# A change to a kernel

A Trainium2 kernel in raw Bass. Each change is traced through the code before it is run; then its result is given, and at the end why.

## The inputs

The reference program's inputs, by name, type and shape:

~~~text
L0_attn_hidden: float32 [4, 512, 256]
L0_attn_time_decay: float32 [256]
L0_attn_time_first: float32 [256]
L0_attn_time_mix_key: float32 [1, 1, 256]
L0_attn_time_mix_value: float32 [1, 1, 256]
L0_attn_time_mix_receptance: float32 [1, 1, 256]
L0_attn_Wk: float32 [256, 256]
L0_attn_Wv: float32 [256, 256]
L0_attn_Wr: float32 [256, 256]
L0_attn_Wo: float32 [256, 256]
L0_ffn_w_router: float32 [16, 256]
L0_ffn_w_gate: float32 [16, 256, 256]
L0_ffn_w_up: float32 [16, 256, 256]
L0_ffn_w_down: float32 [16, 256, 256]
~~~

## The kernel

This version passes the check below. Parts that the changes do not touch are left out, as marked.

~~~python
import concourse.bass as bass
from concourse import mybir
from contextlib import ExitStack
BATCH, SEQ, D = 4, 512, 256
E, TOPK = 16, 4
P = 128
C = D // P
TOK = BATCH * SEQ
T = TOK // P
TB = SEQ // P
ROWS = TOK * TOPK
OUTER = 4
# ... lines 13 to 15 left out
NP = NEED + 2 * BLOCKS
NT = 2 * NP
# ... lines 18 to 21 left out
def rwkv_times_moe(nc, x_in, vec_in, wkT_in, wvT_in, wrT_in, woT_in, wrouT_in, wg_in, wu_in, wd_in, out):
    f32, i32 = mybir.dt.float32, mybir.dt.int32
    f16 = mybir.dt.float16
    ALU = mybir.AluOpType
    ACT = mybir.ActivationFunctionType
    X = mybir.AxisListType.X
# ... lines 28 to 35 left out
    with ctx:
        def sb(name, shape, dt=f32):
            return ctx.enter_context(nc.sbuf_tensor(name, shape, dt))
        def sem(name):
            return ctx.enter_context(nc.semaphore(name))
        wbig = sb("wbig", [P, 3 * C * E * D])
        wgu = wbig[:, 0:2 * C * E * D].rearrange("p (e c n) -> p e c n", c=C, e=E)
        wdn = wbig[:, 2 * C * E * D:].rearrange("p (c e n) -> p c e n", c=C, e=E)
        kT = sb("kT", [P, C, TOK])
        vT = sb("vT", [P, C, TOK])
        rT = sb("rT", [P, C, TOK])
        woT = sb("woT", [P, C, D])
        ident = sb("ident", [P, P])
        vec = sb("vec", [P, 5 * C])
        decay = sb("decay", [P, C])
        tok_idx = sb("tok_idx", [P, NT + 2], i32)
        dst_idx = sb("dst_idx", [P, NT], i32)
        tile_expert = sb("tile_expert", [1, NT], i32)
        used = sb("used", [1, 4], i32)
        slot_done = sb("slot_done", [1, 2 * (TOPK - 1)], i32)
# ... lines 56 to 77 stand in the diff
        hT = carve(2 * 2 * D).rearrange("p (b j c t) -> p b j c t", b=2, j=2, c=C)
        ysb = carve(2 * 2 * D).rearrange("p (b j n) -> p b j n", b=2, j=2)
        mrun = carve(SEQ + 1)
# ... lines 81 to 83 left out
        ta = carve(SEQ)
        tb = carve(SEQ)
        xg_late = carve(2 * 2 * D).rearrange("p (b j n) -> p b j n", b=2, j=2)
# ... lines 87 to 100 stand in the diff
                return v
            names = "abc"[:len(shape)]
            return v.rearrange(f"p ({' '.join(names)}) -> p {' '.join(names)}", **dict(zip(names, shape)))
        stats = scratch(T, 6)
        mv = scratch(T, 2)
# ... lines 106 to 142 stand in the diff
        xre = [kT[:, n % C, (n // C) * SEQ:(n // C + 1) * SEQ].rearrange("p (t n) -> p t n", n=D) for n in range(T // 2)]
        ps = ctx.enter_context(nc.psum_tensor("ps", [P, 8, 512], f32))
        B_XT, B_G, B_HT, B_Y, B_R = 0, 1, 5, 6, 7
        XN_BANK = [(B_XT, B_Y), (B_HT, B_G + 3)]
# ... lines 147 to 173 stand in the diff
        ended_ready, ended_psum, experts_ready = sem("ended_ready"), sem("ended_psum"), sem("experts_ready")
        index_ready, dst_ready = sem("index_ready"), sem("dst_ready")
        pool_turn = sem("pool_turn")
        gi_ready, si_ready, ei_ready = sem("gi_ready"), sem("si_ready"), sem("ei_ready")
        xg_in = [sem(f"xg_in{i}") for i in range(XG)]
        y_out = [sem(f"y_out{i}") for i in range(2)]
        xt_psum, xt_ready = sem("xt_psum"), sem("xt_ready")
        gu_psum, sg_ready, h_ready = sem("gu_psum"), sem("sg_ready"), sem("h_ready")
        ht_psum, ht_ready = sem("ht_psum"), sem("ht_ready")
        y_psum, y_ready = sem("y_psum"), sem("y_ready")
        args_ready, exps_ready = sem("args_ready"), sem("exps_ready")
        wkv_ready = sem("wkv_ready")
        dve_step, pool_step = sem("dve_step"), sem("pool_step")
        y_in = [sem(f"y_in{i}") for i in range(TOPK - 1)]
        y_last_in = [sem(f"y_last_in{i}") for i in range(T // 2)]
        xre_in = sem("xre_in")
        acc_ready, silu_ready, s_psum, ffn_times_s, res_ready = (
            sem("acc_ready"), sem("silu_ready"), sem("s_psum"), sem("ffn_times_s"), sem("res_ready"))
        out_stored = sem("out_stored")
        def wait(eng, s, value):
            if not isinstance(value, int) or value > 0:
                eng.wait_ge(s, value)
# ... lines 196 to 205 left out
        def _(sp):
            for b in range(BATCH):
# ... lines 208 to 229 stand in the diff
                    sp.dma_start(xre[n], out_order(x_in)[:, 2 * n:2 * n + 2, :]).then_inc(xre_in, 16)
            for b in range(BATCH - 1):
# ... lines 232 to 236 left out
            for s in range(TOPK - 1):
                if s == TOPK - 2:
                    reload(BATCH - 1)
                for par in range(2):
                    sp.wait_ge(y_out[par], counts[2 * s + par])
                sp.dma_start(y4[:, :, s, :], y_v[:, :, s, :]).then_inc(y_in[s], 16)
            sp.wait_ge(y_psum, pairs)
            for i in range(2):
                sp.wait_ge(y_out[i], scattered)
            for n in range(T // 2):
                sp.dma_start(y4[:, 2 * n:2 * n + 2, TOPK - 1, :], y_v[:, 2 * n:2 * n + 2, TOPK - 1, :]).then_inc(y_last_in[n], 16)
            for n in range(T // 2):
                sp.wait_ge(res_ready, n + 1)
                sp.dma_start(out_v[:, 2 * n:2 * n + 2, :], acc[:, 2 * n:2 * n + 2, :]).then_inc(out_stored, 16)
            sp.wait_ge(out_stored, 16 * (T // 2))
        @block.gpsimd
        def _(pool):
            done = [0]
            def link(ins):
                done[0] += 1
                ins.then_inc(pool_step, 1)
                pool.wait_ge(pool_step, done[0])
            link(pool.memset(ident[:, :], 0.0))
            pool.affine_select(out=ident[:, :], in_=ident[:, :], compare_op=ALU.not_equal, fill=1.0,
                               base=0, pattern=[[-1, P]], channel_multiplier=1).then_inc(consts, 1)
            pool.memset(mhalf, -0.5).then_inc(consts, 1)
            link(pool.memset(keep, 1.0))
# ... lines 264 to 273 stand in the diff
                          allow_small_or_imprecise_dtypes=True).then_inc(consts, 1)
            pool.wait_ge(consts, N_CONSTS)
            for b in range(BATCH):
                t = slice(b * TB, (b + 1) * TB)
# ... lines 278 to 321 stand in the diff
                    pool.sem_inc(pool_turn, 1)
            def gather_indices(o, half):
                for b in range(XG):
                    if half == 1:
                        wait_alone(xg_in[b], 32 * (2 * o))
                    else:
# ... lines 328 to 334 stand in the diff
                        wait_alone(y_out[par], 16 * (PAIRS * o) if half == 1 else 16 * (PAIRS * o - PAIRS // 2))
                pool.tensor_copy(s_idx[:, PAIRS * half:PAIRS * (half + 1)],
                                 dst_idx[:, bass.ds(2 * PAIRS * o + PAIRS * half, PAIRS)]).then_inc(si_ready, 1)
                wait_alone(si_ready, 2 * o + half + 1)
            def gather(i, par, idx, n):
                wait_alone(xt_psum, i - XG + 1)
                for j in range(2):
                    pool.indirect_dma_start(out=xg[par][:, j, :], out_offset=None, in_=xn_rows,
                                            in_offset=bass.IndirectOffsetOnAxis(ap=idx[:, n + j:n + j + 1], axis=0)
                                            ).then_inc(xg_in[par], 16)
# ... lines 345 to 351 left out
            def step(o):
                for u in range(PAIRS):
                    i = o * PAIRS + u
                    if u == 2:
                        gather_indices(o, 1)
                    if u == 6:
# ... lines 358 to 364 stand in the diff
                        scatter_indices(o, 0)
                    if u == 7:
                        scatter_indices(o, 1)
                    if u >= LAG:
# ... lines 369 to 375 stand in the diff
            gather(NEED, NEED % XG, tok_idx, 2 * NEED)
            scatter(NEED - LAG, 0, dst_idx, 2 * (NEED - LAG))
# ... lines 378 to 382 left out
            pool.tensor_copy(e_idx[:, :], dst_idx[:, bass.ds(2 * last, 2 * (LAG - 1))]).then_inc(ei_ready, 1)
# ... lines 384 to 388 left out
            for n in BACK:
                tt = slice(2 * n, 2 * n + 2)
                pool.wait_ge(scaled_ready, n - BACK[0] + 1)
                add(n, y4[:, tt, 0, :], y4[:, tt, 1, :], half_ready)
            for n in BACK:
                tt = slice(2 * n, 2 * n + 2)
# ... lines 395 to 402 left out
        def _(act):
            for dst, src in ((vec[:, :], vec_in), (wrou[:, :, :], wrouT_in.rearrange("(c p) n -> p c n", p=P))):
                act.dma_start(dst, src).then_inc(route_in, 16)
            for w, src in enumerate((wkT_in, wvT_in, wrT_in)):
                act.dma_start(wT[w], src.rearrange("(c p) n -> p c n", p=P)).then_inc(proj_in, 16)
# ... lines 408 to 437 stand in the diff
                        n = (b * 3 + w) * C + c
                        act.wait_ge(proj_psum, n + 1)
                        dst = (kT, vT, rT)[w][:, c, b * SEQ:(b + 1) * SEQ]
                        src = ps[:, B_G + n % 4, :]
                        if w == 2 and n < 3 * C:
                            act.wait_ge(xn_stored, 16 * BATCH)
                        if w == 2:
# ... lines 445 to 452 stand in the diff
                nc.scalar.copy(xTg[:, par].rearrange("p j c t -> p (j c t)"), ps[:, B_XT, :]).then_inc(xt_ready, 1)
            def silu(i, par):
                act.wait_ge(gu_psum, i + 1)
                wait(act, h_ready, i - 1)
                nc.scalar.activation(sg[:, par], ps[:, B_G + 2 * par:B_G + 2 * par + 2, 0:D], ACT.Silu).then_inc(sg_ready, 1)
            def evac_y(i, par, before):
                act.wait_ge(y_psum, i + 1)
                wait(act, y_out[par], 16 * before)
                nc.scalar.copy(ysb[:, par].rearrange("p j n -> p (j n)"), ps[:, B_Y, :]).then_inc(y_ready, 1)
# ... lines 462 to 493 left out
            for n in range(T // 2):
                act.wait_ge(acc_ready, n + 1)
                tt = slice(2 * n, 2 * n + 2)
                nc.scalar.activation(acc[:, tt, :], acc[:, tt, :], ACT.Silu).then_inc(silu_ready, 1)
        @block.tensor
        def _(pe):
            def product(dst, lhsT, rhs):
                for c in range(C):
# ... lines 502 to 552 stand in the diff
            placed = [0]
            def place_rows(tiles):
                for t in range(placed[0], placed[0] + tiles):
                    pe.wait_ge(ohA_ready, t + 1)
                    pe.wait_ge(ohB_ready, t + 1)
                    for s in range(TOPK):
                        ins = nc.tensor.matmul(table[1 - s // 2], ohB[:, t % RING, s], ohA[:, t % RING, s],
# ... lines 560 to 570 stand in the diff
                wait(pe, xt_ready, i)
                for j in range(2):
# ... lines 573 to 579 left out
            def transpose_h(i, par):
                pe.wait_ge(h_ready, i + 1)
                wait(pe, ht_ready, i)
# ... lines 583 to 596 left out
            def pair(i, u, first=None):
# ... lines 598 to 602 left out
                wait(pe, h_ready, i - 1)
# ... lines 604 to 606 left out
                else:
                    before = experts_of(i - 1)
                    transpose_h(i - 1, 1 - par)
                gate_up(par, 1, now[1]).then_inc(gu_psum, 1)
                if not first:
                    down(i - 1, 1 - par, before)
            def step(o):
# ... lines 614 to 620 stand in the diff
            transpose_x(0, 0)
            pe.wait_ge(wgu_in, 16 * 4)
            pe.wait_ge(proj_out, BATCH * 3 * C)
# ... lines 624 to 633 left out
            pe.wait_ge(wkv_ready, C * BATCH)
# ... lines 635 to 647 left out
        def _(dve):
            V = nc.vector
            base, done = [0], [0]
            def link(ins):
                done[0] += 1
                ins.then_inc(dve_step, 1)
                dve.wait_ge(dve_step, base[0] + done[0])
# ... lines 655 to 660 stand in the diff
                    for t in range(b * TB, (b + 1) * TB):
                        ins = V.bn_stats(stats[:, t, :], x_sb[:, t, :])
# ... lines 663 to 666 left out
                if 0 < b <= 2:
# ... lines 668 to 670 left out
                    V.scalar_tensor_tensor(out=nbias[:, t], in0=mv[:, t, 0], scalar=-1.0, in1=rstd[:, t],
                                           op0=ALU.mult, op1=ALU.mult).then_inc(nbias_ready, 1)
            for b in (2, 3):
                dve.wait_ge(var_ready, b + 1)
                dve.wait_ge(rstd_ready, b + 1)
# ... lines 676 to 739 stand in the diff
                link(V.reciprocal(rinv, rsum))
                V.tensor_tensor(eq4, by_slot(slot), srow.unsqueeze(1).unsqueeze(3).to_broadcast([P, T, TOPK, E]), ALU.is_equal)
# ... lines 742 to 747 left out
                link(V.tensor_tensor(late4, eq4, by_slot(coef), ALU.mult))
                V.tensor_reduce(coef4[:, :, :], late4, X, ALU.add).then_inc(weights_ready, 1)
# ... lines 750 to 758 stand in the diff
                V.tensor_scalar(used[:, 1:2], used[:, 2:3], 1 - LAG, None, ALU.add)
                V.tensor_scalar(used[:, 3:4], used[:, 2:3], 4, None, ALU.logical_shift_left).then_inc(slots_known, 1)
# ... lines 761 to 763 left out
                    V.tensor_scalar(slot_done.rearrange("p (s a) -> p a s", a=2)[:, par, :], endp[:, par, :], 5, None,
                                    ALU.logical_shift_left).then_inc(slots_known, 1)
# ... lines 766 to 784 stand in the diff
                    ins = V.tensor_scalar(ohB[:, t % RING, s], iota16, prow[:, t, s:s + 1], val[:, 1 - s % 2, t:t + 1],
                                          ALU.is_equal, ALU.mult)
                ins.then_inc(ohA_ready, 1)
            dve.wait_ge(oh_used, T)
            V.memset(tok_idx[:, NT:], 0)
# ... lines 790 to 807 stand in the diff
                V.tensor_copy(hT[:, par].rearrange("p j c t -> p (j c t)"), ps[:, B_HT, :]).then_inc(ht_ready, 1)
            def hidden(i, par):
                dve.wait_ge(sg_ready, i + 1)
                wait(dve, ht_psum, i - 1)
                V.tensor_tensor(hid[:, par], sg[:, par], ps[:, B_G + 2 * par:B_G + 2 * par + 2, D:2 * D], ALU.mult).then_inc(h_ready, 1)
# ... lines 813 to 896 left out
            def gated(n):
                tt = slice(2 * n, 2 * n + 2)
# ... lines 899 to 931 left out
~~~

## The check

Each version is built for the chip and then run in the instruction-level simulator with its race detector on. The run must end, and the outputs must be finite and agree with the reference within bounds. A version can fail by a data race, a semaphore race, a deadlock, NaN or inf, wrong values, a read of memory that it has not written, or a refusal by the build. The simulator fills memory that was never written with NaN and refuses most reads of bytes that still belong to an earlier tile. The race detector takes semaphore waits and drains, with what follows from them, as order. Queue order serves between TensorE's matmuls and transposes, except in the row-tile case below; on another engine it does not order a compute instruction's write after an earlier compute instruction's read, whatever the distance. It also counts as data races, when nothing orders them, two engines on one PSUM bank and 32-partition quadrant, reads included; two matmuls from different row tiles of one tiling mode into one bank and quadrant; and two Pool instructions in which different Q7 cores both read or both write the same 16 partitions, the cores being counted from each operand's start partition. A wait on an engine's compute instruction covers its earlier compute instructions. Most reads of SBUF or PSUM bytes last written under another tensor's name are refused, padding included.

## Change 1, to the kernel above

~~~diff
--- before.py
+++ after.py
@@ -56,22 +56,21 @@
         coef4 = sb("coef4", [P, T, TOPK])
         XG = 4
         LAG = 6
-        xg_own = sb("xg", [P, 2, 2, D])
         g_idx = sb("g_idx", [P, 2 * PAIRS], i32)
         s_idx = sb("s_idx", [P, 2 * PAIRS], i32)
         e_idx = sb("e_idx", [P, 2 * (LAG - 1)], i32)
         XNT = C * BATCH * (SEQ + 1)
         MIXN = C * SEQ
-        arena = sb("arena", [P, XNT + 5 * MIXN + 3 * C * D])
+        arena = sb("arena", [P, XNT + 6 * MIXN + 3 * C * D])
         at = [0]
         def carve(n):
             at[0] += n
             return arena[:, at[0] - n:at[0]]
         xnT = carve(XNT).rearrange("p (c b s) -> p c b s", c=C, b=BATCH)
-        diff = [carve(MIXN).rearrange("p (c s) -> p c s", c=C) for _ in range(2)]
-        mix = [carve(MIXN).rearrange("p (c s) -> p c s", c=C) for _ in range(3)]
+        mix = [[carve(MIXN).rearrange("p (c s) -> p c s", c=C) for _ in range(3)] for _ in range(2)]
         wT = [carve(C * D).rearrange("p (c n) -> p c n", c=C) for _ in range(3)]
         at[0] = 0
+        xg_own = carve(2 * 2 * D).rearrange("p (b j n) -> p b j n", b=2, j=2)
         xTg = carve(2 * 2 * D).rearrange("p (b j c t) -> p b j c t", b=2, j=2, c=C)
         sg = carve(2 * 2 * D).rearrange("p (b j n) -> p b j n", b=2, j=2)
         hid = carve(2 * 2 * D).rearrange("p (b j n) -> p b j n", b=2, j=2)
@@ -87,14 +86,15 @@
         xg = [xg_own[:, 0], xg_own[:, 1], xg_late[:, 0], xg_late[:, 1]]
         wrou = sb("wrou", [P, C, E])
         x_sb = rT[:, :, :].rearrange("p c (t n) -> p (c t) n", n=D)
-        EARLY, LATE = 16, 7
-        wdn_flat = wbig[:, 2 * C * E * D:]
-        scr_at, scr_end = [C * E * D - (EARLY + LATE) * D], [C * E * D - LATE * D]
+        SCR = 16
+        late = sb("late", [P, 7 * D])
+        lgT = vT[0:E, 1, :].rearrange("e (b s) -> e b s", b=BATCH)
+        scr_of, scr_at, scr_end = [wbig[:, 2 * C * E * D:]], [C * E * D - SCR * D], [C * E * D]
         def scratch(*shape):
             n = 1
             for s in shape:
                 n *= s
-            v = wdn_flat[:, scr_at[0]:scr_at[0] + n]
+            v = scr_of[0][:, scr_at[0]:scr_at[0] + n]
             scr_at[0] += n
             assert scr_at[0] <= scr_end[0]
             if len(shape) == 1:
@@ -106,37 +106,38 @@
         veps, rstd, nbias = (scratch(T) for _ in range(3))
         mhalf = scratch(TB)
         cgt = scratch(T)
-        gt, eq, pre, pos = (scratch(T, E) for _ in range(4))
-        incl, sel_by_e = (scratch(E, T) for _ in range(2))
+        gt, eq, pre, pos, lg = (scratch(T, E) for _ in range(5))
         ntile, base_row, ones16 = (scratch(E) for _ in range(3))
         ntilei = scratch(E).bitcast(i32)
         m8, k8 = (scratch(T, 8) for _ in range(2))
-        posi, ptilei, prowi = (scratch(T, TOPK).bitcast(i32) for _ in range(3))
-        before, ones = scratch(P), scratch(P)
-        tdiag, tcol, ended = scratch(E)[0:E], scratch(1)[0:E], scratch(NT)[0:E]
-        scr_at[0], scr_end[0] = C * E * D - LATE * D, C * E * D
-        prob, sel, slot, keep, z = (scratch(T, E) for _ in range(5))
+        ntr = scratch(E).bitcast(i32)
+        posi, prowi = (scratch(T, TOPK).bitcast(i32) for _ in range(2))
+        before, ones = (scratch(P // 2).bitcast(f16) for _ in range(2))
+        tdiag, tcol, ended = scratch(E)[0:E], scratch(1)[0:E], scratch(NT // 2).bitcast(f16)[0:E]
+        scr_of[0], scr_at[0], scr_end[0] = late, 0, 7 * D
+        prob, slot, keep, z = (scratch(T, E) for _ in range(4))
+        sel_flat = scratch(T * E // 2).bitcast(f16)
+        sel = sel_flat.rearrange("p (t e) -> p t e", t=T)
         rsum, rinv, wsum, winv = (scratch(T) for _ in range(4))
         ptile, prow = scratch(T * TOPK // 2).bitcast(f16), scratch(T, TOPK)
         val = scratch(2, T)
         iota_row = scratch(P)
         iota16 = scratch(P // 2).bitcast(f16)
+        iota_rows16 = scratch(NT // 2).bitcast(f16)
+        unmix = scratch(3 * C)
         srow = scratch(TOPK)
         padv = scratch(1)
         padt = scratch(NT)
         endi, endp = scratch(TOPK)[0:1].bitcast(i32), scratch(2, TOPK - 1)[0:1].bitcast(i32)
         tend = scratch(E)
         dve_slots = lambda t: 2 + t % 2
-        RING = 8
+        RING = 4
         ohA = sb("ohA", [P, RING, TOPK, NT], f16)
         ohB = sb("ohB", [P, RING, TOPK, P], f16)
-        assert RING * TOPK * P == 2 * 2 * T * TOPK * E
-        late_prod = ohB[:, :, :, :].rearrange("p r s n -> p (r s n)").bitcast(f32)[:, 0:T * TOPK * E].rearrange("p (t n) -> p t n", t=T)
-        eqs = ohB[:, :, :, :].rearrange("p r s n -> p (r s n)").bitcast(f32)[:, T * TOPK * E:].rearrange("p (t n) -> p t n", t=T)
-        wsel = ohA[:, :, :, :].rearrange("p r s n -> p (r s n)").bitcast(f32)[:, 0:T * E].rearrange("p (t n) -> p t n", t=T)
-        coef = ohA[:, :, :, :].rearrange("p r s n -> p (r s n)").bitcast(f32)[:, T * E:2 * T * E].rearrange("p (t n) -> p t n", t=T)
-        after_ohA = ohA[:, :, :, :].rearrange("p r s n -> p (r s n)").bitcast(f32)[:, 2 * T * E:]
-        signed, token, odd, high = (after_ohA[:, n * NT:(n + 1) * NT] for n in range(4))
+        late_prod, eqs = (mix[0][w].rearrange("p c (u n) -> p (c u) n", n=TOPK * E) for w in range(2))
+        wsel, coef = (mix[0][2][:, 0, n * T * E:(n + 1) * T * E].rearrange("p (t n) -> p t n", t=T) for n in range(2))
+        flat_ohA = ohA[:, :, :, :].rearrange("p r s n -> p (r s n)").bitcast(f32)
+        signed, token, odd, high = (flat_ohA[:, n * NT:(n + 1) * NT] for n in range(4))
         y4 = wbig[:, 0:T * TOPK * D].rearrange("p (s t n) -> p t s n", t=T, s=TOPK)
         acc = wbig[:, T * TOPK * D:T * (TOPK + 1) * D].rearrange("p (t n) -> p t n", t=T)
         assert (TOPK - 1) * T * D <= (E - TOPK + 1) * 2 * C * D and T * TOPK * D <= 2 * C * E * D
@@ -147,27 +148,28 @@
         S_BANK = [B_G, B_G + 1, B_G + 2, B_G + 3, B_R, B_XT, B_HT, B_Y]
         FRONT, BACK = range(5), range(5, T // 2)
         logits = ps[:, B_R, 0:T * E].rearrange("p (t e) -> p t e", t=T)
-        prefix = ps[:, B_Y, 0:T * E].rearrange("p (t e) -> p t e", t=T)
-        totals = ps[:, B_Y, T * E:(T + 1) * E]
+        LG_BANK = [B_G, B_G + 1, B_G, B_G + 2]
+        prefix = ps[:, B_Y, 0:(T + 1) * E].rearrange("p (t e) -> p t e", t=T + 1)
+        totals = prefix[:, T, :]
         table = [ps[:, B_HT, 0:NT], ps[:, B_XT, 0:NT]]
         x_in_s = [sem(f"x_in{b}") for b in range(BATCH)]
         route_in, proj_in, wo_in = sem("route_in"), sem("proj_in"), sem("wo_in")
         wgu_in, wdn_in = sem("wgu_in"), sem("wdn_in")
         xn_stored = sem("xn_stored")
         consts = sem("consts")
-        N_CONSTS = 12
+        N_CONSTS = 13
         var_ready, rstd_ready, nbias_ready = sem("var_ready"), sem("rstd_ready"), sem("nbias_ready")
-        rmul_ready, rmix_ready = sem("rmul_ready"), sem("rmix_ready")
-        vmul_ready, vmix_ready = sem("vmul_ready"), sem("vmix_ready")
+        lg_psum, lg_ready, lg_copied = sem("lg_psum"), sem("lg_ready"), sem("lg_copied")
+        unmix_ready, shift_ready = sem("unmix_ready"), sem("shift_ready")
         scaled_ready, half_ready, back_ready = sem("scaled_ready"), sem("half_ready"), sem("back_ready")
         xn_ready = [sem(f"xn_ready{b}") for b in range(BATCH)]
         xnt_psum, xnt_ready = sem("xnt_psum"), sem("xnt_ready")
         zcol = sem("zcol")
-        diff_ready, mix_ready = sem("diff_ready"), sem("mix_ready")
+        mix_ready = sem("mix_ready")
         decay_ready = sem("decay_ready")
         proj_psum, proj_out = sem("proj_psum"), sem("proj_out")
         logits_ready, z_ready, ez_ready = sem("logits_ready"), sem("z_ready"), sem("ez_ready")
-        sel_ready, incl_ready, count_ready = sem("sel_ready"), sem("incl_ready"), sem("count_ready")
+        sel_ready, count_ready = sem("sel_ready"), sem("count_ready")
         digits_ready = sem("digits_ready")
         ohA_ready, ohB_ready, oh_used = sem("ohA_ready"), sem("ohB_ready"), sem("oh_used")
         slots_known, weights_ready = sem("slots_known"), sem("weights_ready")
@@ -208,22 +210,18 @@
                 sp.dma_start(x_sb[:, b * TB:(b + 1) * TB, :], x_v[:, b]).then_inc(x_in_s[b], 16)
             sp.dma_start(woT[:, :, :], woT_in.rearrange("(c p) n -> p c n", p=P)).then_inc(wo_in, 16)
             for b in range(BATCH):
-                sp.wait_ge(xn_ready[b], 1)
+                sp.wait_ge(xn_ready[b], TB)
                 sp.dma_start(xn_v[:, b], x_sb[:, b * TB:(b + 1) * TB, :]).then_inc(xn_stored, 16)
             for half, src in ((0, wg_in), (1, wu_in)):
                 for c in range(C):
                     sp.dma_start(wgu[:, :, c, half * D:(half + 1) * D],
                                  src.rearrange("e (c p) n -> c p e n", p=P)[c]).then_inc(wgu_in, 16)
             wd_v = wd_in.rearrange("e (c p) n -> c p e n", p=P)
-            early_e = C * E - EARLY - LATE
-            sp.dma_start(wdn[:, 0, 0:early_e], wd_v[0][:, 0:early_e]).then_inc(wdn_in, 16)
+            assert SCR == E
+            sp.dma_start(wdn[:, 0], wd_v[0]).then_inc(wdn_in, 16)
             sp.wait_ge(experts_ready, 1)
-            sp.dma_start(wdn[:, 0, early_e:], wd_v[0][:, early_e:]).then_inc(wdn_in, 16)
-            sp.dma_start(wdn[:, 1, 0:E - LATE], wd_v[1][:, 0:E - LATE]).then_inc(wdn_in, 16)
-            sp.wait_ge(index_ready, 1)
+            sp.dma_start(wdn[:, 1], wd_v[1]).then_inc(wdn_in, 16)
             sp.wait_ge(slots_known, 3)
-            sp.wait_ge(weights_ready, 1)
-            sp.dma_start(wdn[:, 1, E - LATE:], wd_v[1][:, E - LATE:]).then_inc(wdn_in, 16)
             def reload(b):
                 sp.wait_ge(wkv_ready, C * (b + 1))
                 for n in range(C * b, C * (b + 1)):
@@ -264,10 +262,11 @@
             pool.memset(keep[:, :, 0:1], 0.0).then_inc(consts, 1)
             pool.memset(ones, 1.0).then_inc(consts, 1)
             pool.memset(ones16, 1.0).then_inc(consts, 1)
-            link(pool.memset(before, -1.0))
-            pool.affine_select(out=before, in_=before, compare_op=ALU.is_ge, fill=0.0,
-                               base=0, pattern=[[-1, P]], channel_multiplier=1).then_inc(consts, 1)
+            link(pool.memset(before, 1.0))
+            pool.affine_select(out=before, in_=before, compare_op=ALU.is_gt, fill=0.0,
+                               base=0, pattern=[[1, P]], channel_multiplier=-1).then_inc(consts, 1)
             for dst, pattern, base, chan in ((iota_row, [[1, P]], 0, 0), (iota16, [[1, P]], 0, 0),
+                                             (iota_rows16, [[P, NT]], 0, 0),
                                              (srow, [[1, TOPK]], 1, 0), (padv, [[1, 1]], ROWS + 1, 1),
                                              (val[:, 0, :], [[P, T]], 1, 1), (val[:, 1, :], [[-P, T]], -1, -1)):
                 pool.iota(dst, pattern, base=base, channel_multiplier=chan,
@@ -278,44 +277,17 @@
                 pool.wait_ge(var_ready, b + 1)
                 link(pool.tensor_scalar(veps[:, t], mv[:, t, 1], LN_EPS, None, ALU.add))
                 pool.tensor_tensor(rstd[:, t], veps[:, t], mhalf, ALU.pow).then_inc(rstd_ready, 1)
-            def token_diff(b):
-                pool.wait_ge(xnt_ready, C * (b + 1))
-                if b == 1:
-                    pool.wait_ge(zcol, 1)
-                    pool.wait_ge(diff_ready, 1)
-                if b >= 2:
-                    pool.wait_ge(mix_ready, b)
-                    pool.wait_ge(rmul_ready, b - 1)
-                pool.tensor_tensor(diff[b % 2], xnT[:, :, b, 1:SEQ + 1], xnT[:, :, b, 0:SEQ], ALU.subtract).then_inc(diff_ready, 1)
-            def add_before(b, w):
-                if w == 2:
-                    pool.wait_ge(rmul_ready, b + 1)
-                    pool.tensor_tensor(mix[2], mix[2], xnT[:, :, b, 0:SEQ], ALU.add).then_inc(rmix_ready, 1)
-                else:
-                    pool.wait_ge(vmul_ready, b)
-                    pool.tensor_tensor(mix[1], mix[1], xnT[:, :, b, 0:SEQ], ALU.add).then_inc(vmix_ready, 1)
-            token_diff(1)
-            add_before(0, 2)
-            token_diff(2)
-            add_before(1, 1)
-            add_before(1, 2)
-            token_diff(3)
-            add_before(2, 1)
             pool.wait_ge(digits_ready, 1)
             for t in range(T):
-                if t == 7:
-                    add_before(2, 2)
-                if t == 14:
-                    add_before(3, 1)
                 if t >= RING:
                     pool.wait_ge(oh_used, t - RING + 1)
                 for s in range(dve_slots(t), TOPK):
                     ins = pool.tensor_scalar(ohB[:, t % RING, s], iota_row, prow[:, t, s:s + 1], val[:, 1 - s % 2, t:t + 1],
                                              ALU.is_equal, ALU.mult)
                 ins.then_inc(ohB_ready, 1)
-            add_before(3, 2)
             pool.wait_ge(index_ready, 1)
             pool.wait_ge(xn_stored, 16 * BATCH)
+            pool.wait_ge(mix_ready, 2 * 3)
             def wait_alone(s, value):
                 wait(pool, s, value)
                 if not isinstance(value, int):
@@ -328,7 +300,7 @@
                         wait_alone(xg_in[b], 32 * (2 * o - 1))
                 pool.tensor_copy(g_idx[:, PAIRS * half:PAIRS * (half + 1)],
                                  tok_idx[:, bass.ds(2 * PAIRS * o + PAIRS * half, PAIRS)]).then_inc(gi_ready, 1)
-                wait_alone(gi_ready, 2 * o + half + 1)
+                wait_alone(gi_ready, 2 * o + half)
             def scatter_indices(o, half):
                 if not isinstance(o, int) or o > 0:
                     for par in range(2):
@@ -358,7 +330,7 @@
                         gather_indices(o + 1, 0)
                     if u == 2 and isinstance(o, int) and o == 0:
                         pool.wait_ge(proj_psum, BATCH * 3 * C)
-                    gather(i, u % XG, g_idx, 2 * u)
+                    gather(i, u % XG, tok_idx if isinstance(o, int) and o == 0 and u < XG else g_idx, 2 * u)
                     if u == 4:
                         if isinstance(o, int) and o == 0:
                             pool.wait_ge(dst_ready, 1)
@@ -369,7 +341,6 @@
                         scatter(i - LAG, u % 2, s_idx, 2 * (u - LAG))
                     elif not isinstance(o, int) or o > 0:
                         scatter(i - LAG, u % 2, s_idx, 2 * (u - LAG + PAIRS))
-            gather_indices(0, 0)
             outer_steps(pool, step)
             pool.wait_ge(slots_known, 3)
             blocks, last = pairs_used(pool)
@@ -408,30 +379,37 @@
             def normalise(b):
                 act.wait_ge(nbias_ready, b + 1)
                 for t in range(b * TB, (b + 1) * TB):
-                    ins = nc.scalar.activation(x_sb[:, t, :], x_sb[:, t, :], ACT.Identity,
-                                               bias=nbias[:, t:t + 1], scale=rstd[:, t:t + 1])
-                ins.then_inc(xn_ready[b], 1)
+                    nc.scalar.activation(x_sb[:, t, :], x_sb[:, t, :], ACT.Identity,
+                                         bias=nbias[:, t:t + 1], scale=rstd[:, t:t + 1]).then_inc(xn_ready[b], 1)
             def evac_xnt(b):
                 for c in range(C):
                     act.wait_ge(xnt_psum, C * b + c + 1)
                     nc.scalar.copy(xnT[:, c, b, 1:SEQ + 1], ps[:, XN_BANK[b % 2][c], :]).then_inc(xnt_ready, 1)
-            def scale_diff(b, w):
-                act.wait_ge(diff_ready, b + 1)
+            def shifted(b, w):
+                act.wait_ge(xnt_ready, C * (b + 1))
                 if b == 0:
-                    act.wait_ge(route_in, 16 * 2)
-                wait(act, proj_psum, ((b - 1) * 3 + w + 1) * C)
+                    act.wait_ge(zcol, 1)
+                    act.wait_ge(unmix_ready, 1)
+                if b >= 2:
+                    act.wait_ge(proj_psum, ((b - 2) * 3 + w + 1) * C)
                 for c in range(C):
-                    ins = nc.scalar.activation(mix[w][:, c, :], diff[b % 2][:, c, :], ACT.Copy,
-                                               scale=vec[:, (2 + w) * C + c:(2 + w) * C + c + 1])
-                ins.then_inc(rmul_ready if w == 2 else vmul_ready, 1)
+                    ins = nc.scalar.activation(mix[b % 2][w][:, c, :], xnT[:, c, b, 0:SEQ], ACT.Copy,
+                                               scale=unmix[:, w * C + c:w * C + c + 1])
+                ins.then_inc(shift_ready, 1)
+            act.wait_ge(route_in, 16 * 2)
+            nc.scalar.activation(decay[:, :], vec[:, 0:C], ACT.Exp).then_inc(decay_ready, 1)
             normalise(0)
             normalise(1)
-            for b in range(BATCH):
-                evac_xnt(b)
-            scale_diff(0, 2)
-            nc.scalar.activation(decay[:, :], vec[:, 0:C], ACT.Exp).then_inc(decay_ready, 1)
-            act.wait_ge(z_ready, 1)
-            nc.scalar.activation(prob, z, ACT.Exp).then_inc(ez_ready, 1)
+            evac_xnt(0)
+            evac_xnt(1)
+            shifted(0, 0)
+            shifted(0, 1)
+            evac_xnt(2)
+            shifted(0, 2)
+            shifted(1, 0)
+            evac_xnt(3)
+            shifted(1, 1)
+            shifted(1, 2)
             for b in range(BATCH):
                 for w in range(3):
                     for c in range(C):
@@ -445,8 +423,11 @@
                             nc.scalar.activation(dst, src, ACT.Sigmoid).then_inc(proj_out, 1)
                         else:
                             nc.scalar.copy(dst, src).then_inc(proj_out, 1)
-                    if b + 1 < BATCH and w > 0:
-                        scale_diff(b + 1, w)
+                    if b == 0 and w == 0:
+                        act.wait_ge(z_ready, 1)
+                        nc.scalar.activation(prob, z, ACT.Exp).then_inc(ez_ready, 1)
+                    if b + 2 < BATCH:
+                        shifted(b + 2, w)
             def evac_x(i, par):
                 act.wait_ge(xt_psum, i + 1)
                 wait(act, gu_psum, i - 1)
@@ -502,51 +483,67 @@
                     ins = nc.tensor.matmul(dst, lhsT(c), rhs(c), start=(c == 0), stop=(c == C - 1))
                 return ins
             def transpose_xn(b):
-                pe.wait_ge(xn_ready[b], 1)
                 for c in range(C):
                     wait(pe, xnt_ready, C * (b - 2) + c + 1)
                     for t in range(TB):
+                        if c == 0:
+                            pe.wait_ge(xn_ready[b], t + 1)
                         ins = nc.tensor.transpose(ps[:, XN_BANK[b % 2][c], t * P:(t + 1) * P],
                                                   x_sb[:, b * TB + t, c * P:(c + 1) * P], ident[:, :])
                     ins.then_inc(xnt_psum, 1)
             def route(b):
                 pe.wait_ge(xnt_ready, C * (b + 1))
-                for t in range(b * TB, (b + 1) * TB):
-                    at_t = 1 + (t - b * TB) * P
-                    ins = product(logits[:, t, :], lambda c: xnT[:, c, b, at_t:at_t + P], lambda c: wrou[:, c, :])
+                if b == 2:
+                    pe.wait_ge(lg_ready, 1)
+                product(ps[0:E, LG_BANK[b], :], lambda c: wrou[:, c, :], lambda c: xnT[:, c, b, 1:SEQ + 1]).then_inc(lg_psum, 1)
+            def logits_back(b):
+                pe.wait_ge(lg_ready, b + 1)
+                if b > 0:
+                    pe.wait_ge(lg_copied, b)
+                for t in range(TB):
+                    ins = nc.tensor.transpose(logits[:, b * TB + t, :], lgT[:, b, t * P:(t + 1) * P], ident[0:E, 0:E])
                 ins.then_inc(logits_ready, 1)
             pe.wait_ge(consts, N_CONSTS)
             transpose_xn(0)
             transpose_xn(1)
             pe.wait_ge(route_in, 16 * 2)
-            for b in range(2, BATCH):
-                route(b - 2)
-                transpose_xn(b)
-            route(BATCH - 2)
-            route(BATCH - 1)
+            route(0)
+            transpose_xn(2)
+            route(1)
+            logits_back(0)
+            transpose_xn(3)
+            route(2)
+            logits_back(1)
+            route(3)
+            logits_back(2)
             pe.wait_ge(proj_in, 16 * 3)
             def project(b, between=lambda n: None):
                 for w in range(3):
-                    if w == 0 or b == 0 and w == 1:
-                        pe.wait_ge(mix_ready, b + 1 + (w if b == 0 else 1))
-                    elif w == 1:
-                        pe.wait_ge(vmix_ready, b)
-                    else:
-                        pe.wait_ge(rmix_ready, b + 1)
+                    pe.wait_ge(mix_ready, b * 3 + w + 1)
                     for c in range(C):
                         n = (b * 3 + w) * C + c
                         wait(pe, proj_out, n - 3)
                         product(ps[:, B_G + n % 4, :], lambda h: wT[w][:, h, c * P:(c + 1) * P],
-                                lambda h: mix[w][:, h, :]).then_inc(proj_psum, 1)
+                                lambda h: mix[b % 2][w][:, h, :]).then_inc(proj_psum, 1)
                         between(w * C + c)
-            def count_rows(n):
+            def count_rows(b):
+                pe.wait_ge(sel_ready, b + 1)
+                for t in range(b * TB, (b + 1) * TB):
+                    later = T - t
+                    nc.tensor.matmul(prefix[:, t + 1:, :], ones, sel[:, t, :].unsqueeze(1).to_broadcast([P, later, E]),
+                                     start=(t == 0), stop=False)
+                    ins = nc.tensor.matmul(prefix[:, t, :], before, sel[:, t, :], start=False, stop=(t == T - 1))
+                if b == BATCH - 1:
+                    ins.then_inc(count_ready, 1)
+            def between0(n):
+                if n == 0:
+                    logits_back(BATCH - 1)
+                    count_rows(0)
+                    count_rows(1)
+                if n == 1:
+                    count_rows(2)
                 if n == 2:
-                    flat_sel = sel.rearrange("p t e -> p (t e)")
-                    pe.wait_ge(sel_ready, 1)
-                    nc.tensor.matmul(ps[:, B_Y, 0:T * E], before, flat_sel, start=True, stop=False)
-                    pe.wait_ge(incl_ready, 1)
-                    nc.tensor.matmul(ps[:, B_Y, 0:T * E], ones, incl.rearrange("p e t -> p t e"), start=False, stop=True)
-                    nc.tensor.matmul(totals, ones, incl[:, :, T - 1], start=True, stop=True).then_inc(count_ready, 1)
+                    count_rows(3)
             def count_ended():
                 pe.wait_ge(ended_ready, 1)
                 nc.tensor.matmul(ps[0:1, B_R, 0:NT], ones[0:E, 0:1], ended, start=True, stop=True).then_inc(ended_psum, 1)
@@ -560,11 +557,11 @@
                                                start=(t == 0 and s % 2 == 0), stop=(t == T - 1 and s % 2 == 1))
                     ins.then_inc(oh_used, 1)
                 placed[0] += tiles
-            project(0, count_rows)
-            project(1, lambda n: place_rows((0, 0, 0, 1, 2, 2)[n]))
+            project(0, between0)
+            project(1, lambda n: place_rows((0, 1, 1, 1, 1, 2)[n]))
             count_ended()
-            project(2, lambda n: place_rows((2, 2, 2, 2, 3, 0)[n]))
-            project(3)
+            project(2, lambda n: place_rows((1, 1, 1, 2, 1, 1)[n]))
+            project(3, lambda n: place_rows((2, 1, 0, 0, 0, 0)[n]))
             assert placed[0] == T
             def transpose_x(i, b):
                 pe.wait_ge(xg_in[b], 8 * (i - b + XG))
@@ -614,7 +611,7 @@
                 first = isinstance(o, int) and o == 0
                 for u in range(PAIRS):
                     if first and u == 1:
-                        pe.wait_ge(wdn_in, 16 * 4)
+                        pe.wait_ge(wdn_in, 16 * 2)
                     pair(o * PAIRS + u, u, first_experts if first and u == 0 else None)
             pe.wait_ge(experts_ready, 1)
             first_experts = experts_of(0)
@@ -655,6 +652,8 @@
             def inner(a, n=E):
                 return a.unsqueeze(2).to_broadcast([a.shape[0], a.shape[1], n])
             V.memset(xnT[:, :, :, 0:1], 0.0).then_inc(zcol, 1)
+            dve.wait_ge(route_in, 16 * 2)
+            V.tensor_scalar(unmix, vec[:, 2 * C:5 * C], -1.0, 1.0, ALU.mult, ALU.add).then_inc(unmix_ready, 1)
             for b in range(BATCH + 1):
                 if b < BATCH:
                     dve.wait_ge(x_in_s[b], 16)
@@ -676,64 +675,71 @@
                 for t in range(b * TB, (b + 1) * TB):
                     ins = V.tensor_scalar(x_sb[:, t, :], x_sb[:, t, :], mv[:, t, 0:1], rstd[:, t:t + 1],
                                           ALU.subtract, ALU.mult)
-                ins.then_inc(xn_ready[b], 1)
-            dve.wait_ge(xnt_ready, C)
-            dve.wait_ge(zcol, 1)
-            V.tensor_tensor(diff[0], xnT[:, :, 0, 1:SEQ + 1], xnT[:, :, 0, 0:SEQ], ALU.subtract).then_inc(diff_ready, 1)
-            def mixes(b):
-                dve.wait_ge(diff_ready, b + 1)
-                if b == 0:
-                    dve.wait_ge(route_in, 16 * 2)
-                for w in range(2 if b == 0 else 1):
-                    wait(dve, proj_psum, ((b - 1) * 3 + w + 1) * C)
-                    for c in range(C):
-                        m = vec[:, (2 + w) * C + c:(2 + w) * C + c + 1]
-                        ins = V.scalar_tensor_tensor(out=mix[w][:, c, :], in0=diff[b % 2][:, c, :], scalar=m,
-                                                     in1=xnT[:, c, b, 0:SEQ], op0=ALU.mult, op1=ALU.add)
-                    ins.then_inc(mix_ready, 1)
-            mixes(0)
+                ins.then_inc(xn_ready[b], TB)
+            def mixed(b, w):
+                dve.wait_ge(shift_ready, b * 3 + w + 1)
+                for c in range(C):
+                    ins = V.scalar_tensor_tensor(out=mix[b % 2][w][:, c, :], in0=xnT[:, c, b, 1:SEQ + 1],
+                                                 scalar=vec[:, (2 + w) * C + c:(2 + w) * C + c + 1],
+                                                 in1=mix[b % 2][w][:, c, :], op0=ALU.mult, op1=ALU.add)
+                ins.then_inc(mix_ready, 1)
             flat = lambda a: a.rearrange("p a b -> p (a b)")
-            dve.wait_ge(logits_ready, BATCH)
-            for t in range(T):
-                ins = V.max(m8[:, t, :], logits[:, t, :])
-            link(ins)
-            kth = m8[:, :, TOPK - 1]
+            def evac_logits(b):
+                dve.wait_ge(lg_psum, b + 1)
+                V.tensor_copy(lgT[:, b, :], ps[0:E, LG_BANK[b], :]).then_inc(lg_ready, 1)
+            def choose(b):
+                tt = slice(b * TB, (b + 1) * TB)
+                dve.wait_ge(logits_ready, b + 1)
+                V.tensor_copy(lg[:, tt], logits[:, tt]).then_inc(lg_copied, 1)
+                dve.wait_ge(lg_copied, b + 1)
+                for t in range(b * TB, (b + 1) * TB):
+                    ins = V.max(m8[:, t, :], lg[:, t, :])
+                link(ins)
+                kth = m8[:, tt, TOPK - 1]
+                V.tensor_tensor(gt[:, tt], lg[:, tt], inner(kth), ALU.is_gt)
+                link(V.tensor_tensor(eq[:, tt], lg[:, tt], inner(kth), ALU.is_equal))
+                V.tensor_reduce(cgt[:, tt], gt[:, tt], X, ALU.add)
+                link(V.tensor_tensor_scan(flat(pre[:, tt]), flat(keep[:, tt]), flat(eq[:, tt]), 0.0, ALU.mult, ALU.add))
+                link(V.tensor_tensor(pre[:, tt], pre[:, tt], inner(cgt[:, tt]), ALU.add))
+                link(V.scalar_tensor_tensor(out=eq[:, tt], in0=pre[:, tt], scalar=float(TOPK), in1=eq[:, tt],
+                                            op0=ALU.is_le, op1=ALU.mult))
+                V.tensor_tensor(sel[:, tt], gt[:, tt], eq[:, tt], ALU.add).then_inc(sel_ready, 1)
             dve.wait_ge(consts, N_CONSTS)
-            V.tensor_tensor(gt, logits, inner(kth), ALU.is_gt)
-            link(V.tensor_tensor(eq, logits, inner(kth), ALU.is_equal))
-            V.tensor_reduce(cgt, gt, X, ALU.add)
-            link(V.tensor_tensor_scan(flat(pre), flat(keep), flat(eq), 0.0, ALU.mult, ALU.add))
-            link(V.tensor_tensor(pre, pre, inner(cgt), ALU.add))
-            link(V.scalar_tensor_tensor(out=eq, in0=pre, scalar=float(TOPK), in1=eq, op0=ALU.is_le, op1=ALU.mult))
-            link(V.tensor_tensor(sel_by_e.rearrange("p e t -> p t e"), gt, eq, ALU.add))
-            V.tensor_tensor(sel, gt, eq, ALU.add).then_inc(sel_ready, 1)
-            V.tensor_tensor_scan(flat(incl), flat(keep), flat(sel_by_e), 0.0, ALU.mult, ALU.add).then_inc(incl_ready, 1)
-            dve.wait_ge(sel_ready, 1)
-            V.tensor_tensor(z, logits, inner(m8[:, :, 0]), ALU.subtract).then_inc(z_ready, 1)
+            dve.wait_ge(decay_ready, 1)
+            V.tensor_scalar(decay[:, :], decay[:, :], -1.0, None, ALU.mult)
+            evac_logits(0)
+            mixed(0, 0)
+            evac_logits(1)
+            choose(0)
+            mixed(0, 1)
+            evac_logits(2)
+            choose(1)
+            mixed(0, 2)
+            evac_logits(3)
+            choose(2)
+            choose(3)
+            dve.wait_ge(sel_ready, BATCH)
+            V.tensor_tensor(z, lg, inner(m8[:, :, 0]), ALU.subtract).then_inc(z_ready, 1)
             dve.wait_ge(count_ready, 1)
             link(V.tensor_scalar(ntilei, totals, float(P - 1), None, ALU.add))
-            link(V.tensor_scalar(ntilei, ntilei, 7, None, ALU.logical_shift_right))
-            link(V.tensor_copy(ntile, ntilei))
+            link(V.tensor_scalar(ntr, ntilei, P - 1, None, ALU.bitwise_and))
+            link(V.tensor_tensor(ntile, ntilei, ntr, ALU.subtract))
             link(V.tensor_tensor_scan(tend, ones16, ntile, 0.0, ALU.mult, ALU.add))
-            link(V.tensor_tensor(base_row, tend, ntile, ALU.subtract))
-            link(V.tensor_scalar(base_row, base_row, float(P), 1.0, ALU.mult, ALU.add))
-            link(V.tensor_tensor(pos, prefix, base_row.unsqueeze(1).to_broadcast([P, T, E]), ALU.add))
+            link(V.scalar_tensor_tensor(out=base_row, in0=tend, scalar=1.0, in1=ntile, op0=ALU.add, op1=ALU.subtract))
+            link(V.tensor_tensor(pos, prefix[:, 0:T, :], base_row.unsqueeze(1).to_broadcast([P, T, E]), ALU.add))
             link(V.tensor_tensor(pos, pos, sel, ALU.mult))
             for t in range(T):
                 ins = V.max(k8[:, t, :], pos[:, t, :])
             link(ins)
             link(V.tensor_scalar(posi, k8[:, :, 0:TOPK], -1.0, None, ALU.add))
-            V.tensor_scalar(ptilei, posi, 7, None, ALU.logical_shift_right)
             link(V.tensor_scalar(prowi, posi, P - 1, None, ALU.bitwise_and))
             V.tensor_copy(prow, prowi)
-            V.tensor_copy(ptile, flat(ptilei)).then_inc(digits_ready, 1)
-            dve.wait_ge(decay_ready, 1)
-            V.tensor_scalar(decay[:, :], decay[:, :], -1.0, None, ALU.mult)
-            mixes(1)
+            V.tensor_tensor(ptile.rearrange("p (t s) -> p t s", t=T), posi, prowi, ALU.subtract).then_inc(digits_ready, 1)
             eq4 = eqs.rearrange("p t (s e) -> p t s e", s=TOPK)
             by_slot = lambda a: a.unsqueeze(2).to_broadcast([P, T, TOPK, E])
             def row_weights():
                 dve.wait_ge(ez_ready, 1)
+                dve.wait_ge(proj_psum, (BATCH - 1) * 3 * C)
                 V.tensor_reduce(rsum, prob, X, ALU.add)
                 link(V.tensor_tensor_scan(flat(slot), flat(keep), flat(sel), 0.0, ALU.mult, ALU.add))
                 V.tensor_tensor(slot, slot, sel, ALU.mult)
@@ -750,9 +756,9 @@
             def ended_before():
                 link(V.tensor_tensor(tdiag, tend[0:E, :], ident[0:E, 0:E], ALU.mult))
                 link(V.tensor_reduce(tcol, tdiag, X, ALU.add))
-                V.tensor_scalar(ended, iota_row[0:E, 0:NT], tcol, None, ALU.is_ge).then_inc(ended_ready, 1)
+                V.tensor_scalar(ended, iota_row[0:E, 0:NT], float(P), tcol, ALU.mult, ALU.is_ge).then_inc(ended_ready, 1)
             def slots_done():
-                link(V.tensor_copy(endi, tend[0:1, E - TOPK:E]))
+                link(V.tensor_scalar(endi, tend[0:1, E - TOPK:E], 1.0 / P, None, ALU.mult))
                 link(V.tensor_scalar(used[:, 0:1], endi[:, TOPK - 1:TOPK], 3, None, ALU.add))
                 link(V.tensor_scalar(used[:, 0:1], used[:, 0:1], 2, None, ALU.logical_shift_right))
                 link(V.tensor_scalar(used[:, 2:3], used[:, 0:1], 1, None, ALU.logical_shift_left))
@@ -766,19 +772,21 @@
             def expert_of_tiles():
                 dve.wait_ge(ended_psum, 1)
                 V.tensor_scalar(tile_expert[:, :], ps[0:1, B_R, 0:NT], float(E - 1), None, ALU.min).then_inc(experts_ready, 1)
-            ended_before()
             dve.wait_ge(digits_ready, 1)
+            MIX_AT = {0: (1, 0), 2: (1, 1), 4: (1, 2), 6: (2, 0), 8: (2, 1), 9: (2, 2), 11: (3, 0), 13: (3, 1)}
             for t in range(T):
-                if t == T // 2 + 1:
+                if t in MIX_AT:
+                    mixed(*MIX_AT[t])
+                if t == 6:
+                    ended_before()
+                if t == 10:
                     expert_of_tiles()
-                if t == T // 2:
-                    mixes(2)
                 if t % 2 == 0:
                     r = t % RING
                     if t >= RING:
                         dve.wait_ge(oh_used, t + 2 - RING)
                     V.tensor_tensor(ohA[:, r:r + 2].rearrange("p r s n -> p (r s) n"),
-                                    iota16[:, 0:NT].unsqueeze(1).to_broadcast([P, 2 * TOPK, NT]),
+                                    iota_rows16.unsqueeze(1).to_broadcast([P, 2 * TOPK, NT]),
                                     ptile[:, t * TOPK:(t + 2) * TOPK].unsqueeze(2).to_broadcast([P, 2 * TOPK, NT]),
                                     ALU.is_equal)
                 for s in range(dve_slots(t)):
@@ -790,18 +798,17 @@
             V.tensor_scalar(high[:, :], table[1], 0.0, float(2 * TOK), ALU.not_equal, ALU.mult)
             link(V.tensor_copy(signed[:, :], table[0]))
             link(V.tensor_tensor(signed[:, :], signed[:, :], table[1], ALU.add))
+            link(V.scalar_tensor_tensor(out=token[:, :], in0=signed[:, :], scalar=-1.0, in1=signed[:, :], op0=ALU.mult, op1=ALU.max))
+            link(V.tensor_scalar(dst_idx[:, :], token[:, :], -1.0, None, ALU.add))
+            V.tensor_scalar(tok_idx[:, 0:NT], dst_idx[:, :], TOK - 1, None, ALU.bitwise_and).then_inc(index_ready, 1)
+            mixed(3, 2)
             V.tensor_scalar(padt, signed[:, :], 0.0, padv, ALU.is_equal, ALU.mult)
-            link(V.scalar_tensor_tensor(out=token[:, :], in0=signed[:, :], scalar=-1.0, in1=signed[:, :], op0=ALU.mult, op1=ALU.max))
-            link(V.scalar_tensor_tensor(out=dst_idx[:, :], in0=token[:, :], scalar=-1.0, in1=padt, op0=ALU.add, op1=ALU.add))
-            V.tensor_scalar(tok_idx[:, 0:NT], dst_idx[:, :], TOK - 1, None, ALU.bitwise_and).then_inc(index_ready, 1)
-            mixes(3)
-            V.tensor_copy(token[:, :], dst_idx[:, :])
             link(V.tensor_scalar(odd[:, :], signed[:, :], 0.0, float(TOK), ALU.is_lt, ALU.mult))
-            link(V.tensor_tensor(token[:, :], token[:, :], odd[:, :], ALU.add))
-            V.tensor_tensor(dst_idx[:, :], token[:, :], high[:, :], ALU.add).then_inc(dst_ready, 1)
+            V.scalar_tensor_tensor(out=token[:, :], in0=token[:, :], scalar=-1.0, in1=padt, op0=ALU.add, op1=ALU.add)
+            link(V.tensor_tensor(odd[:, :], odd[:, :], high[:, :], ALU.add))
+            V.tensor_tensor(dst_idx[:, :], token[:, :], odd[:, :], ALU.add).then_inc(dst_ready, 1)
             slots_done()
             row_weights()
-            dve.wait_ge(rmix_ready, BATCH)
             def evac_h(i, par):
                 dve.wait_ge(ht_psum, i + 1)
                 wait(dve, y_psum, i - 1)
~~~

### Trace

**Step 1. The hunks in order.**
- `xg_own` moves from its own tensor into `arena` at offset 0. `mix` becomes two sets of three; `diff` goes.
- Scratch: all 16*D words of `wdn[:, 1]`, plus a new tensor `late` (7*D). `before`, `ones`, `sel` and `ended` become f16. `lgT` aliases `vT[0:E, 1]`. `RING` goes from 8 to 4, and `late_prod, eqs, wsel, coef` move to `mix[0]`.
- PSUM: `LG_BANK` is added; `prefix` takes (T+1)*E columns. `N_CONSTS` becomes 13, and semaphores are swapped.
- SP: `xn_ready` counts to TB, and `wdn` loads in two pieces.
- Pool: the token mixing goes; the first four pairs gather through `tok_idx`.
- ACT: `shifted` is added. PE: transposed logits, incremental `count_rows`, new placing lists. DVE: `mixed`, `choose`, positions in rows, `MIX_AT`, a shorter index tail.

**Step 2. Space.** Lines 13 to 15 are left out, so NT is not printed. OUTER=4 with `PAIRS` 8 suggests NEED=32 and NT=80, taken here as an inference. Bytes per partition after:
- wbig 98304, kT/vT/rT 49152, woT 2048, ident 512, vec 40
- arena (4104+6144+1536)*4 = 47136, late 7168, ohB 4096, ohA 32*80 = 2560
- coef4 256, wrou 128, index tensors 968, small ones 216

The sum is 212584, against the roughly 212,800 (about 208 KiB) that the Trainium skill's SBUF page leaves after the descriptor scratch. Before, it was 212072. It fits by about 200, provided that no unseen tensor or padding exceeds that. Scratch: the `wdn` part uses about 2125 of 4096 and `late` about 1693 of 1792, so the asserts hold.

**Step 3. Does the overlay collide with live data?** xnT is [0,4104), mix[0] is [4104,7176), mix[1] is [7176,10248), wT follows. `xg_own` [0,1024) covers c=0, b=0 and most of b=1. Pool does `pool.wait_ge(mix_ready, 2 * 3)`, and each `mixed` waits `shift_ready`, so both readers of those batches are done; `index_ready` covers the PE routes. `xTg` [1024,2048) touches b=3, read by `mixed(3, 2)`; ACT writes it only after its projection loop, whose last `proj_psum` needs `mix_ready` 12. `xg_late` lies after 7681; its first gather, at u==2, waits `proj_psum` 24.

**Step 4. May `row_weights` write mix[0]?** It waits `proj_psum` 18, which is batches 0 to 2; batch 3 uses mix[1]. `hT` [4096,5120) later overwrites `late_prod`. The last read of that is the unlinked `tensor_reduce(coef4...)`. `evac_h` waits `ht_psum`, PE waits `h_ready`, and `hidden` increments that after `row_weights` on DVE, so the read is covered. `ysb` follows through `y_psum`.

**Step 5. Scratch under the second `wdn` load.** SP waits `experts_ready`, at t=10. The scratch still to be read then would have to be in `wdn[:, 1]`. `z, prob, keep, sel, slot, tend, ptile, prow, val` are all in `late`. `posi`/`prowi` precede `digits_ready`; `ended` and `ones` are last read by `count_ended`, which `expert_of_tiles` awaited. PE now waits 16 * 2 for two loads, which agrees.

**Step 6. Logits path, counts by hand.** `route` uses banks 1, 2, 1, 3. Batch 2 reuses bank 1 after `lg_ready` 1. Projection n=0 takes bank 1 with `lg_ready` 3 already passed in `logits_back(2)`; n=1 takes bank 2; n=2 takes bank 3 after `logits_back(3)` waited 4. n=3 takes bank 4, whose reader `evac_xnt(3)` is covered by `route(3)` waiting `xnt_ready` 8. Bank 7 is rewritten only after `lg_copied` b. `lgT` is overwritten by ACT at w=1, after a `proj_psum` that follows `logits_back(3)` on PE. All transposes out of `lgT` have K=16 at partition 0, hence one row tile.

**Step 7. Can the start-up interlock?** DVE runs evac 0, mixed(0,0), evac 1, choose 0, mixed(0,1), evac 2, choose 1, mixed(0,2), evac 3, choose 2, choose 3. ACT gives the first six shifts without any projection wait. `choose(3)` needs `logits_back(3)`, after product n=0, which needs only `mix_ready` 1. ACT's `z_ready` wait follows n=0,1 evacuations; no cycle.

**Step 8. The ring of 4.** PE places 0,1,1,1,1,2, then 1,1,1,2,1,1, then 2,1: 6+7+3 = 16. DVE at t=4 wants `oh_used` 2; tiles 0 and 1 are placed after products 1 and 2 of project(1), which need `mix_ready` 5, given at t=2. Product 4 needs 6, given at t=4 before its wait. `count_ended` needs t=6's `ended_before`, which also precedes the wait. In project(2), product 3 places tile 10, and t=10 needs `oh_used` 8: tiles 6, 7 were placed earlier. At t=14 it needs 12, met by product 4's tile 11. `mixed(3, 2)` comes after `index_ready`; only project(3) w=2 waits for it. Pool's wait t-3 frees exactly slot t%4.

**Step 9. Has-written bits in `prefix`.** At t=0 the `ones` matmul starts on columns 16 to 271 and clears the bank's bits; the `before` matmul then finds columns 0 to 15 clear and overwrites, as the Trainium skill's PSUM page describes. Later tiles add. `before[k,m]` is 1 for m>k, an exclusive count, and slot T holds the totals. Bank 6's reader `evac_xnt(2)` was awaited.

**Step 10. Arithmetic.** `ntile` is rounded rows, `base_row` is tend+1-ntile, so `posi` matches the old value. `ptile` holds multiples of 128 up to 79*128, exact in f16, compared with `iota_rows16`. `ended` multiplies by P and `endi` divides. Mixing is prev*(1-m)+x*m, equal to the old form. An empty slot gives -1 & 2047 = 2047, a valid row; `dst_idx` still gets `padt`.

**Step 11. Tail hazards.** `dst_idx` is rewritten after the `tok_idx` read; the link on `odd` covers that. `token` reads `padt` after the same link, and the last link covers `token`. `high` and `signed` are linked.

**Step 12. Smaller counts.** The consts come to 13. `gi_ready`: (0,1) waits 1, (1,0) waits 2. `ins.then_inc(xn_ready[b], TB)` adds 4 from a compute instruction, while the Trainium skill's quick reference gives "compute semaphores by 1". No printed line in the passing code shows a larger compute step, so a refusal cannot be ruled out; nothing printed shows one either.

**Step 13. Forecast.** No certain fault was met. The remaining risks are the step of 4 and the thin space margin, both possible build refusals. The riskiest new access is the `mix[0]` reuse in `row_weights`, closed by `dve.wait_ge(proj_psum, (BATCH - 1) * 3 * C)`. The version is expected to pass.

Verdict before the run: it passes the check (chance of passing: 80 in 100).

### Result

The version passed the check. It also gave the right result on a Trainium2 chip.

## Why change 1 passed

A near version failed with a data race:

~~~text
RaceCondition: Single-core race (core 0)
READ(rT) without proper synchronization with prior op WRITE(rT) which is Activation instruction #8, but this READ is only synchronized with Activation instructions through #7. The current op is SDMA packets on HWDGE queue of SP (qSPDynamicHW) engines 0,1,2,3,4,5,6,7,8,9,10,11,12,13,14,15 (#5 on engine 0).
Prior Instruction I-853 : ACT Activation out=[dt.float32@rT_set+256:[[4096, 128], [1, 256]]] in=[dt.float32@rT_set+256:[[4096, 128], [1, 256]], dt.float32@wbig_set+20641:[[24576, 128], [1, 1]], dt.float32@wbig_set+20625:[[24576, 128], [1, 1]], 0] func=ActivationFunctionType.Identity  update:S[xn_ready0]++1
[cut]
~~~

From that version to this one (the hunks that bear on the fault; 7 others are left out):

~~~diff
--- before.py
+++ after.py
@@ -211,5 +211,5 @@
             sp.dma_start(woT[:, :, :], woT_in.rearrange("(c p) n -> p c n", p=P)).then_inc(wo_in, 16)
             for b in range(BATCH):
-                sp.wait_ge(xn_ready[b], 1)
+                sp.wait_ge(xn_ready[b], TB)
                 sp.dma_start(xn_v[:, b], x_sb[:, b * TB:(b + 1) * TB, :]).then_inc(xn_stored, 16)
             for half, src in ((0, wg_in), (1, wu_in)):
~~~

The place where the near version broke is the handoff of `x_sb` from ACT to SP. Before the change, only the last of the four activations in `normalise(b)` incremented `xn_ready[b]`, so a count of 1 covered the whole batch. Now each `.then_inc(xn_ready[b], 1)` fires per tile, so that PE can start early with `pe.wait_ge(xn_ready[b], t + 1)`. SP stores all four tiles in one DMA, so it needs all four increments: `sp.wait_ge(xn_ready[b], TB)`. For batches 2 and 3, DVE supplies them at once with `ins.then_inc(xn_ready[b], TB)`.

The near version kept SP at `sp.wait_ge(xn_ready[b], 1)`. Its message names I-853, an ACT `Identity` writing `rT_set+256`, which is tile 1 since `D` is 256. SP's read was ordered only through Activation #7 while the write was #8, so the wait covered tile 0 and tiles 1 to 3 were unordered.

The deciding rule is in the check and the message: only waits and drains order two queues, and a wait on an engine's compute instruction covers its compute instructions up to the one that supplied the count. The old increment on the last activation, with a wait of 1, protected the passing kernel.

The trace in hindsight. The forecast was right, but no step decided this risk. Step 1 notes that "`xn_ready` counts to TB" and step 12 checks only the DVE increment; SP's `sp.wait_ge(xn_ready[b], TB)` against four ACT increments was never closed, and step 13 ranks the `mix[0]` reuse first instead.

Step 7 is false in "which needs only `mix_ready` 1": ahead of product n=0 PE also waits `proj_in` 48 and, in `logits_back(2)`, `lg_ready` 3 and `lg_copied` 2. Those waits still form no cycle.

Steps 2 and 10 rest on NT=80, a guess from left-out lines; step 3's `xg_late` offset also spans left-out lines.

The result settles both doubts of step 13: neither the space nor the semaphore step of 4 is refused, and the chip run was right.

To carry over. When a semaphore increment moves from the last instruction of a group to every instruction, recount each waiter: one that reads the whole group and relies on that semaphore alone must wait for the full count, and where one loop waits on several such semaphores for one constant value, as SP does on `xn_ready[b]`, the producer of each must reach that value, and not before the last instruction of its group.
